# A change to a kernel

A Trainium2 kernel in raw Bass. Each change is traced through the code before it is run; then its result is given, and at the end why.

## The inputs

From the reference program:

~~~python
kernel_name = 'mk_xattn_ffn_d1_seqx_r2_a729a8'
~~~

The reference program's inputs, by name, type and shape:

~~~text
x: float32 [8, 1024, 512]
ctx_768: float32 [8, 64, 384]
L0_xattn_Wq: float32 [512, 512]
L0_xattn_bq: float32 [512]
L0_xattn_Wk: float32 [384, 512]
L0_xattn_bk: float32 [512]
L0_xattn_Wv: float32 [384, 512]
L0_xattn_bv: float32 [512]
L0_xattn_Wo: float32 [512, 512]
L0_xattn_bo: float32 [512]
L0_ffn_W1: float32 [512, 2048]
L0_ffn_b1: float32 [2048]
L0_ffn_quantum_phases: float32 [2048]
L0_ffn_quantum_weights_real: float32 [2048]
L0_ffn_quantum_weights_imag: float32 [2048]
L0_ffn_W2: float32 [2048, 512]
L0_ffn_b2: float32 [512]
~~~

## The kernel

This version passes the check below. Parts that the changes do not touch are left out, as marked.

~~~python
from contextlib import ExitStack
import math
import numpy as np
import concourse.bass as bass
from concourse import mybir
F32 = mybir.dt.float32
F32R = mybir.dt.float32r
I32 = mybir.dt.int32
ALU = mybir.AluOpType
ACT = mybir.ActivationFunctionType
AX_X = mybir.AxisListType.X
P = 128
BANKS, BANK = 8, 512
B, N, C = 8, 1024, 512
# ... lines 15 to 21 left out
TILES = B * N // TOK
TPB = N // TOK
NB = TOK // P
KC = C // P
# ... lines 26 to 34 left out
FFN_PAIRS = TILES // 2
PLAIN = 2
# ... lines 37 to 54 left out
LAG_A = 2
# ... lines 56 to 58 left out
LATE_STAGE = STAGE + NB
ACTS = LAG_B + 1
XBUFS = 2
O_BUFS = 7
STEPS_A = GROUPS + LAG_A + NB
# ... lines 64 to 69 left out
GUARDED = TILES - 2
# ... lines 71 to 107 left out
def xattn_ffn(nc, x, ctxt, wq, bq, wk, bk, wv, bv, wo, bo, w1, b1, phases, w_real, w_imag,
              w2, b2, out, x1_dram, k_dram, v_dram, u_dram, turn_dram, w1s, w2s):
    x_rows = x.rearrange("b (t n p) c -> (b t) p n c", n=NB, p=P)
    x1_rows = x1_dram.rearrange("(t n p) c -> t p n c", n=NB, p=P)
    out_rows = out.rearrange("b (t n p) c -> (b t) p n c", n=NB, p=P)
    stack = ExitStack()
    with stack:
        def sem(name):
            return stack.enter_context(nc.semaphore(name))
        def sems(name, n):
            return [sem(f"{name}{i}") for i in range(n)]
        def sbuf(where, name, shape, dt=F32):
            return where.enter_context(nc.sbuf_tensor(name, shape, dt))
# ... lines 121 to 141 left out
        bo_row = sbuf(stack, "bo_row", [P, C])
        x_sb = [sbuf(stack, f"x_sb{i}", [P, NB, C]) for i in range(XBUFS)]
# ... lines 144 to 210 left out
        b2_row = sbuf(pb, "b2_row", [P, C])
# ... lines 212 to 216 left out
        ctx_in, kw_in, vw_in, par_in, b2_in = (sem(n) for n in ("ctx_in", "kw_in", "vw_in", "par_in", "b2_in"))
        bk_in, bv_row_in, bo_in = (sem(n) for n in ("bk_in", "bv_row_in", "bo_in"))
        rows_half = sem("rows_half")
        a_turned, a_moved, a_back = sem("a_turned"), sems("a_moved", 2), sems("a_back", 2)
# ... lines 221 to 224 left out
        kt_stored = sems("kt_stored", KC)
        quarters_in, kbd_in = sems("quarters_in", KC), sems("kbd_in", PAIRS)
# ... lines 227 to 229 left out
        vbd_in = sems("vbd_in", PAIRS)
# ... lines 231 to 233 left out
        x_in = sems("x_in", XBUFS)
        first_in = sems("first_in", NB)
        res_in, x1_stored = sems("res_in", NB), sems("x1_stored", NB)
        out_stored, last_stored = sems("out_stored", XBUFS), sem("last_stored")
        weights_in = sems("weights_in", W1_SLOTS)
        wq_in, wo_in, w1_in = weights_in[:KC], weights_in[KC:], weights_in
        stage_in = sems("stage_in", STAGE) + kt_stored
        w_hi_done, w_lo_done = sem("w_hi_done"), sem("w_lo_done")
# ... lines 242 to 248 stand in the diff
        top_done, shift_done, exp_done = sem("top_done"), sem("shift_done"), sem("exp_done")
        total_done, inv_done, prob_done = sem("total_done"), sem("inv_done"), sem("prob_done")
        pt_psum, pt_hi_done, pt_lo_done = sem("pt_psum"), sem("pt_hi_done"), sem("pt_lo_done")
        o_psum, o_hi_done, o_lo_done = sem("o_psum"), sem("o_hi_done"), sem("o_lo_done")
        y_psum, y_done = sem("y_psum"), sem("y_done")
# ... lines 254 to 259 left out
        c12_done, c21_done, c22_done, hid_done = (sem(n) for n in ("c12_done", "c21_done", "c22_done", "hid_done"))
        turns_done, whole_done, frac_done = sem("turns_done"), sem("whole_done"), sem("frac_done")
        sin_done, wave_done = sem("sin_done"), sem("wave_done")
        act_hi_done, act_lo_done = sem("act_hi_done"), sem("act_lo_done")
        f_psum, rows_psum, y2_done = sem("f_psum"), sem("rows_psum"), sem("y2_done")
# ... lines 265 to 272 stand in the diff
            ffn_chunks += [("w2", f)] + [("w1", HALF1 + f)] * (f < FC - HALF1)
        FFN_CHUNKS = len(ffn_chunks)
        w1_split = {f: SPLIT0 + n + 1 for n, (kind, f) in enumerate(ffn_chunks) if kind == "w1"}
        w2_split = {f: SPLIT0 + n + 1 for n, (kind, f) in enumerate(ffn_chunks) if kind == "w2"}
        def chunk_source(n):
# ... lines 278 to 284 left out
        def staged(n):
            late = (n - HALF1) // LATE_STAGE + 1
            return 16 * (n // STAGE + 1 if n < HALF1 else late + (HALF1 // STAGE if stage_slot(n) < STAGE else 1))
# ... lines 288 to 301 left out
        def pair_summed(j):
            p, rest = divmod(j - SUMS_AT, SUMS_EACH)
            return p if 0 <= p < FP and not rest else None
        def x_loads(T):
            return 16 * ((T + 1) // XBUFS - (T >= TILES and T % XBUFS == 0))
        def stats_blocks(i):
            if i < 2:
                return i + 1, range(NB)
            t, n = divmod(i, KC)
            return t + 2, half_blocks(n) if t and n < 2 and t + 2 < TILES else range(0)
        def scaled_tile(i):
            T = i // KC + 2
# ... lines 314 to 319 stand in the diff
            return range(part * NB // 2, (part + 1) * NB // 2)
        SQ = 32
        moved_out = turn_dram.rearrange("h b j a y -> h a j b y")
        moved_in = turn_dram.rearrange("h b j a y -> h (b j) (a y)").rearrange("h p (q x) -> h p q x", q=KC * NB)
        kt_squares = kt[:].bitcast(F32).rearrange("p g s c -> p (g s c)")
        def rows_to_turn(T, half):
            return x_sb[T % XBUFS][:, 2 * half:2 * half + 2, :].rearrange("p n (k b j) -> p k b n j", k=KC, b=NB)
# ... lines 327 to 330 left out
        def x_flat(T):
            return x_sb[T % XBUFS][:].rearrange("p n c -> p (n c)")
# ... lines 333 to 358 left out
        def chain_at(i, kind):
            return PLAIN * FC + 4 * i + kind
        def first_half(T, c):
            return 2 * FC * T + c
        def second_half(T, c):
            return 2 * FC * T + FC + c
        def plain_hid(j):
# ... lines 366 to 373 stand in the diff
                t, f = divmod(j, FC)
                order.append(("chunk", j))
                if f >= LAG_B:
                    order.append(("second", j - LAG_B))
# ... lines 378 to 392 left out
        def sum_parts(p):
            parts = sum_raw[:, p % 2].rearrange("p f (c x) -> p f c x", c=2)
            a11, a12, a21, a22 = (parts[:, f, c] for f in range(2) for c in range(2))
            return ((sums[:, 1], a21, a22, ALU.add), (sums[:, 2], a11, a21, ALU.subtract),
                    (sums[:, 0], sums[:, 1], a11, ALU.subtract), (sums[:, 3], a12, sums[:, 0], ALU.subtract))
        def add_parts(engine, p):
            for n, (to, a, b, op) in enumerate(sum_parts(p)):
# ... lines 400 to 402 left out
                elif n > 1:
# ... lines 404 to 407 left out
        def _(sp):
            def load_chunk(n):
                if STAGE <= n < HALF1 + STAGE:
                    sp.wait_ge(w_lo_done, SPLIT0 + n - STAGE + 1)
                elif n >= HALF1 + LATE_STAGE:
                    sp.wait_ge(w_lo_done, SPLIT0 + n - LATE_STAGE + 1)
                sp.dma_start(as_chunk(n, stage_row(n)), chunk_source(n)).then_inc(stage_in[stage_slot(n)], 16)
            def load_x(t):
                if t >= XBUFS:
                    sp.wait_ge(xt_lo_done, KC * (t - XBUFS + 1))
                sp.dma_start(x_sb[t % XBUFS][:], x_rows[t]).then_inc(x_in[t % XBUFS], 16)
# ... lines 419 to 432 left out
            def place_first_keys(g):
                sp.wait_ge(kt_lo_done, g + 1)
                sp.wait_ge(kbd_zeroed, 1)
                for h in range(HG):
                    rows, cols = slice(h * D, (h + 1) * D), slice(h * KEYS, (h + 1) * KEYS)
                    sp.dma_start(kbd[rows, g, :, cols].bitcast(F32), kt[rows, g % 2, :, 0:KEYS].bitcast(F32))\
                        .then_inc(kbd_first[g], 16)
            def place_keys(b, pair):
                groups = slice(2 * pair, 2 * pair + 2)
# ... lines 442 to 445 left out
                for h in range(HG):
                    rows, cols = slice(h * D, (h + 1) * D), slice(h * KEYS, (h + 1) * KEYS)
# ... lines 448 to 453 left out
            def place_values(b, pair):
# ... lines 455 to 460 left out
                for half in range(2):
                    places = vbd[half * KEYS:(half + 1) * KEYS, pair].bitcast(F32).rearrange("p s g (j c) -> p (s g j) c", j=PAIRS)
                    cols = slice(half * D, (half + 1) * D)
                    values = v_dram[b][:, pair].rearrange("k s (q c) -> k (s q) c", c=2 * D)
                    sp.dma_start(places[:, :, cols], values[:, :, cols]).then_inc(vbd_in[pair], 16)
            def store_part(half, n):
# ... lines 467 to 470 left out
                cols = slice(part * 2 * P, (part + 1) * 2 * P)
                sp.dma_start(w1s[half * FP // 2:(half + 1) * FP // 2, PRODUCTS.index(name), :, cols].rearrange("g p x -> p g x"),
                             w1_half[:, :, f, part, c * 2 * P:(c + 1) * 2 * P].bitcast(F32)).then_inc(parts_stored[half], 16)
            for blk in range(NB):
                sp.dma_start(x_sb[0][:, blk, :], x_rows[0][:, blk, :]).then_inc(first_in[blk], 16)
# ... lines 476 to 499 left out
            sp.dma_start(bo_row[:], bo.partition_broadcast(P)).then_inc(bo_in, 16)
# ... lines 501 to 509 left out
            for n in range(TILES * NB):
                t, blk = divmod(n, NB)
# ... lines 512 to 530 left out
                sp.dma_start(x1_rows[t][:, blk, :], res[:, blk, :]).then_inc(x1_stored[blk], 16)
                if 0 < n < TILES * NB - NB + 1:
                    t1, blk1 = divmod(n + NB - 1, NB)
                    sp.wait_ge(x1_stored[blk1], 16 * t1)
                    sp.dma_start(res[:, blk1, :], x_rows[t1][:, blk1, :]).then_inc(res_in[blk1], 16)
                if blk == NB - 1 and t < HALF1:
                    load_chunk(STAGE + t)
                if blk == NB - 1 and HALF1 <= t < HALF1 + 2 * len(W1_PARTS):
# ... lines 539 to 544 stand in the diff
                    sp.dma_start(x_sb[1][:], x1_rows[1]).then_inc(x_in[1], 16)
            def rows_out(T, half):
                w = turned_at(T)
                sp.wait_ge(a_turned, 2 * w + half + 1)
                sp.wait_ge(a_back[half], 16 * w)
# ... lines 550 to 556 left out
            def load_w1(n):
                if n >= W1_SLOTS:
                    sp.wait_ge(prod, n - W1_SLOTS + 1)
                elif n == 0:
# ... lines 561 to 565 left out
                pair, m = divmod(n % (NP * FP), NP)
# ... lines 567 to 590 left out
            def load_rows(T):
                if T == PLAIN:
                    sp.wait_ge(xt_psum, KC * (TURNED + 1))
                elif T == PLAIN + 1:
                    sp.wait_ge(xt_lo_done, KC * (TILES + 2))
                else:
# ... lines 597 to 610 stand in the diff
                sp.dma_start(out_rows[T], acc[:, T % 2]).then_inc(out_stored[T % 2], 16)
            load_rows(2)
            sp.wait_ge(last_done, 2)
            for blk in range(NB):
                sp.wait_ge(x1_stored[blk], 16 * TILES)
            for n in later_chunks(1):
                load_chunk(n)
            for j in range(PLAIN * FC):
# ... lines 619 to 622 left out
                if j == 2:
                    sp.dma_start(b2_row[:], b2.partition_broadcast(P)).then_inc(b2_in, 16)
# ... lines 625 to 639 left out
                if pair_summed(j - 2) is not None:
# ... lines 641 to 658 left out
            for T in range(1, FFN_PAIRS):
                more = T + 1 < FFN_PAIRS
                for kind, at, name in events(T):
                    if kind == "product":
# ... lines 663 to 675 left out
                        if name == "P7" and p in (5, 7) and more:
                            for half in range(2):
                                rows_back(2 * T + 2 + (p == 7), half)
                    else:
                        if at + W2_SLOTS < 2 * FC * FFN_PAIRS:
                            load_w2(at + W2_SLOTS)
                        for p, s, half in ((3, 0, 0), (4, 0, 1), (5, 1, 0), (6, 1, 1)):
                            if more and at == first_half(T, 2 * p - 1):
# ... lines 684 to 686 left out
                        if more and at == second_half(T, 7):
# ... lines 688 to 698 left out
        def _(pool):
# ... lines 700 to 717 left out
            def values_to_lo(n):
                pool.wait_ge(vn_hi_done, n + 1)
                pool.tensor_tensor(v_parts[:, :, 1, :], by_pair(v_sb[:, n, :]), v_parts[:, :, 0, :].bitcast(F32), ALU.subtract)\
                    .then_inc(vn_lo_done, 1)
            def q_to_lo(i):
# ... lines 723 to 739 stand in the diff
                pool.wait_ge(par_step, done + 1)
                pool.tensor_scalar(tmp, tmp, ROUND, None, ALU.subtract).then_inc(par_step, 1)
                pool.wait_ge(par_step, done + 2)
                for n, two_pi_part in enumerate((PI_A, PI_B, PI_C)):
                    pool.tensor_scalar(part, tmp, -two_pi_part, None, ALU.mult).then_inc(par_step, 1)
                    pool.wait_ge(par_step, done + 3 + 2 * n)
                    pool.tensor_tensor(dst, dst if n else src, part, ALU.add).then_inc(par_step, 1)
# ... lines 747 to 749 left out
            pool.tensor_scalar(red[:, 2, :], red[:, 1, :], math.pi / 2, None, ALU.add).then_inc(par_step, 1)
# ... lines 751 to 757 left out
            pool.tensor_tensor(red[:, 2, :], red[:, 6, :], red[:, 1, :], ALU.add).then_inc(par_step, 1)
# ... lines 759 to 761 left out
            def scale_rows(i):
                if i:
                    pool.wait_ge(inv_done, i)
                    rows = prob[:, (i - 1) % SCORE_BUFS]
                    pool.tensor_tensor(rows, rows, inv[:, (i - 1) % 2, :].unsqueeze(2)
                                       .to_broadcast([P, NB * HG, KEYS]), ALU.mult).then_inc(prob_done, 1)
            for i in range(GROUPS + 1):
                if i:
# ... lines 770 to 773 left out
                    pool.tensor_tensor(halves[:], rows[:, :, 0:KEYS // 2], rows[:, :, KEYS // 2:KEYS], ALU.add)\
# ... lines 775 to 781 left out
                if i < GROUPS:
                    pool.wait_ge(top_done, i + 1)
                    rows = prob[:, i % SCORE_BUFS]
                    pool.tensor_tensor(rows, rows, top[:, i % 2, :].unsqueeze(2).to_broadcast([P, NB * HG, KEYS]),
                                       ALU.subtract).then_inc(shift_done, 1)
                if i + 1 < GROUPS and i not in (KC, KC + 1):
                    q_to_lo(i + 1)
                if scales_last(i):
# ... lines 790 to 795 stand in the diff
                        pool.tensor_tensor(wo_lo[:, k, :], res[:, k, :], wo_hi[:, k, :].bitcast(F32), ALU.subtract)\
                            .then_inc(w_lo_done, 1)
            pool.wait_ge(nan_count, 4)
            count = pool.alloc_register("rows_without_nan")
            pool.reg_load(count, ok_count[0:1, 0:1])
# ... lines 801 to 805 left out
            def added(instruction):
                instruction.then_inc(fix_add, 1)
                fixed[1] += 1
                pool.wait_ge(fix_add, fixed[1])
            def stored(rows, tile):
                pool.dma_start(rows, tile).then_inc(fix_out, 16)
                fixed[2] += 1
                pool.wait_ge(fix_out, 16 * fixed[2])
            def uniform(n, rows, tile, u_row, room, b):
# ... lines 815 to 820 stand in the diff
                    added(pool.tensor_scalar(room.bitcast(I32), room, 0.0, None, ALU.is_equal))
                    added(pool.tensor_tensor(row.bitcast(I32), row.bitcast(I32), room.bitcast(I32), ALU.mult))
                stored(rows(x1_rows), tile)
            def spoil(t):
                rows, outs, u_row = x_sb[0][:], x_sb[1][:], temps[:, 0, 0:C]
# ... lines 826 to 828 left out
                added(pool.tensor_tensor(rows, rows, u_row.unsqueeze(1).to_broadcast([P, NB, C]), ALU.add))
                added(pool.tensor_scalar(rows, rows, 0.0, None, ALU.mult))
                width = C
                while width > 1:
                    width //= 2
                    added(pool.tensor_tensor(rows[:, :, 0:width], rows[:, :, 0:width], rows[:, :, width:2 * width], ALU.add))
                added(pool.tensor_tensor(outs, outs, rows[:, :, 0:1].to_broadcast([P, NB, C]), ALU.add))
                stored(out_rows[t], outs)
            def fold(tile, room, width, adds, moves):
                while width > 1:
# ... lines 839 to 842 left out
                    pool.tensor_tensor(tile[0:width], tile[0:width], room[0:width], ALU.add).then_inc(mean_step, 1)
# ... lines 844 to 846 left out
            def mean_outputs():
                tile, room, adds, moves = x_sb[0], x_sb[1], 0, 0
                u_quads = u_dram.rearrange("(h b) c -> h b c", b=NB)
                pool.wait_ge(vn_stored, 16 * (B // 2))
                for quad in range(B // NB):
# ... lines 852 to 857 left out
                    pool.tensor_tensor(tile[0:KEYS], tile[0:KEYS], room[0:KEYS], ALU.add).then_inc(mean_step, 1)
# ... lines 859 to 877 left out
                for quad in range(B // NB):
                    for b in range(NB):
                        pool.tensor_tensor(tile[:], weights, means[:, :, NB * quad + b].unsqueeze(2).to_broadcast([P, KC, C]),
                                           ALU.mult).then_inc(mean_step, 1)
                        pool.wait_ge(mean_step, adds + 1)
                        pool.tensor_tensor(tile[:, 0:2, :], tile[:, 0:2, :], tile[:, 2:4, :], ALU.add).then_inc(mean_step, 1)
                        pool.wait_ge(mean_step, adds + 2)
                        pool.tensor_tensor(room[:, b, :], tile[:, 0, :], tile[:, 1, :], ALU.add).then_inc(mean_step, 1)
                        adds += 3
                        pool.wait_ge(mean_step, adds)
                    adds, moves = fold(room, tile, P, adds, moves)
                    pool.dma_start(u_quads[quad:quad + 1], room[0:1]).then_inc(mean_moved, 16)
                    moves += 1
                    pool.wait_ge(mean_moved, 16 * moves)
# ... lines 892 to 912 stand in the diff
                            t // TPB)
            pool.memset(ones[:], 1.0).then_inc(last_done, 1)
            for j in range(FC + HALF1):
                pool.wait_ge(turns_done, j + 1)
                if j == 3:
# ... lines 918 to 946 stand in the diff
            with pool.If_ne(count, P):
                for s in range(2):
                    pool.wait_ge(out_stored[s], 16 * (FFN_PAIRS - s))
                pool.wait_ge(last_stored, 16 * NB)
# ... lines 951 to 953 left out
        def _(act):
# ... lines 955 to 968 left out
            def layer_rows(T, blocks, half_done=None):
                if 0 < T < TILES:
                    act.wait_ge(x_in[T % XBUFS], x_loads(T))
                act.wait_ge(shift_rows_done, T + 1)
                for n in blocks:
                    rows = x_sb[T % XBUFS][:, n, :]
                    last = act.activation(rows, rows, ACT.Identity, bias=shift_rows[:, T % 2, n:n + 1],
                                          scale=rstd[:, T % 2, n:n + 1])
                last.then_inc(xn_done if NB - 1 in blocks or T == 0 else half_done, 1)
# ... lines 978 to 998 left out
            act.wait_ge(first_in[0], 16)
# ... lines 1000 to 1027 left out
            for i in range(GROUPS + LAG_A):
                t, g = divmod(i, KC)
                late = i - LAG_A
# ... lines 1031 to 1046 left out
                if late >= 0:
                    for j in range(PAIRS):
                        act.wait_ge(pt_psum, late * PAIRS + j + 1)
                        if late and j == 0:
                            act.wait_ge(o_psum, late)
# ... lines 1052 to 1075 left out
                if late >= 0:
                    act.wait_ge(o_psum, late + 1)
                    if late >= O_BUFS:
                        act.wait_ge(y_psum, NB * ((late - O_BUFS) // KC + 1))
                    act.activation(o_hi[:, late % O_BUFS, :], psum[:, o_bank(i), :], ACT.Copy).then_inc(o_hi_done, 1)
# ... lines 1081 to 1093 left out
            def operand_hi(T, j):
# ... lines 1095 to 1098 left out
                elif name == "B22":
# ... lines 1100 to 1105 left out
                elif slot_of(j) < 2:
                    act.wait_ge(h_psum, PLAIN * FC)
# ... lines 1108 to 1136 left out
            def keep_p1(i):
                act.wait_ge(prod, at_prod(i, "P1"))
                if i == 0:
                    act.wait_ge(act_lo_done, PLAIN * FC - 2)
                act.wait_ge(v_done, i)
                act.activation(p1_sb[:], psum[:, BANK_OF["P1"], :], ACT.Copy).then_inc(p1_done, 1)
            def turn(i, kind):
# ... lines 1144 to 1148 left out
                elif kind == 1:
                    act.wait_ge(c21_done, i + 1)
                    source, shift = hid[:, 1, :], p_shift[:, 2 * p + 1:2 * p + 2]
                elif kind == 2:
# ... lines 1153 to 1169 left out
            def positive(e):
                T, r = divmod(e, 2 * FC)
# ... lines 1172 to 1176 left out
                elif r < FC:
# ... lines 1178 to 1183 left out
            for j in range(PLAIN * FC):
# ... lines 1185 to 1200 left out
                if j == 0:
                    for blk in range(NB):
                        act.wait_ge(x1_stored[blk], 16 * TILES)
# ... lines 1204 to 1206 left out
                if pair_summed(j) is not None:
# ... lines 1208 to 1211 left out
            j = PLAIN * FC
# ... lines 1213 to 1217 left out
            for T in range(1, FFN_PAIRS):
                more = T + 1 < FFN_PAIRS
                for p in range(FP):
# ... lines 1221 to 1229 left out
                    for at, s, half in ((3, 0, 0), (3, 0, 1), (5, 1, 0), (5, 1, 1)):
                        if more and p == at:
# ... lines 1232 to 1243 left out
                for c in range(SWEPT if more else FC):
                    if c + 2 < FC:
                        positive(second_half(T, c + 2))
                    if more and c in XT_AT:
                        operand_hi(T + 1, XT_AT.index(c))
        @block.vector
        def _(dve):
            def layer_stats(T, blocks):
                if T and T < TILES:
                    dve.wait_ge(x_in[T % XBUFS], x_loads(T))
                if T >= 2:
# ... lines 1255 to 1265 stand in the diff
                if NB - 1 in blocks:
                    dve.wait_ge(stats_raw, NB * (T + 1))
                    for n in range(NB):
                        last = dve.bn_aggr(mv[:, T % 2, n, :], stats[:, T % 2, n, :])
                    last.then_inc(stats_done, 1)
                    dve.wait_ge(stats_done, T + 1)
                    dve.tensor_scalar(var_eps[:, T % 2, :], mv[:, T % 2, :, 1], EPS, None, ALU.add)\
                        .then_inc(eps_done, 1)
            def layer_shift(T):
                dve.wait_ge(rstd_done, T + 1)
                dve.scalar_tensor_tensor(out=shift_rows[:, T % 2, :], in0=mv[:, T % 2, :, 0], scalar=-1.0,
                                         in1=rstd[:, T % 2, :], op0=ALU.mult, op1=ALU.mult)\
                    .then_inc(shift_rows_done, 1)
# ... lines 1279 to 1294 left out
            def turn_late_rows(T, half):
# ... lines 1296 to 1301 left out
                if T >= 2 * PLAIN:
# ... lines 1303 to 1313 left out
            dve.wait_ge(shift_rows_done, 1)
            for n in range(1, NB):
                last = dve.tensor_scalar(x_sb[0][:, n, :], x_sb[0][:, n, :], rstd[:, 0, n:n + 1],
                                         shift_rows[:, 0, n:n + 1], ALU.mult, ALU.add)
# ... lines 1318 to 1322 left out
            def keys_to_lo(g):
                dve.wait_ge(kt_hi_done, g + 1)
                dve.scalar_tensor_tensor(out=kt[:, g % 2, 1, :], in0=psum[:, K_BANKS[g], :], scalar=bk_sb[:, g:g + 1],
                                         in1=kt[:, g % 2, 0, :].bitcast(F32), op0=ALU.add, op1=ALU.subtract)\
                    .then_inc(kt_lo_done, 1)
            def values_rows(n):
# ... lines 1329 to 1331 left out
                dve.tensor_tensor(v_sb[:, n, :], psum[:, V_BANKS[n], :], bv_row[:], ALU.add).then_inc(vn_done, 1)
# ... lines 1333 to 1353 left out
            def o_to_lo(i):
                late = i - LAG_A
                if 1 <= late <= GROUPS:
                    dve.wait_ge(o_hi_done, late)
                    slot = (late - 1) % O_BUFS
# ... lines 1359 to 1384 left out
            def pt_to_lo(i):
                late = i - LAG_A
                if 0 <= late < GROUPS:
                    for j in range(PAIRS):
                        dve.wait_ge(pt_hi_done, late * PAIRS + j + 1)
                        dve.tensor_tensor(pt_lo[:, j, :], psum[:, pt_bank(i, j), :], pt_hi[:, j, :].bitcast(F32),
                                          ALU.subtract).then_inc(pt_lo_done, 1)
            def output_row(i):
                n = i - LAG_A - KC
                if 0 <= n < TILES * NB:
                    dve.wait_ge(res_in[n % NB], 16 * (n // NB + 1))
                    dve.wait_ge(y_psum, n + 1)
                    dve.tensor_tensor(res[:, n % NB, :], psum[:, y_bank(i), :], res[:, n % NB, :], ALU.add)\
                        .then_inc(y_done, 1)
            for i in range(STEPS_A):
                t, g = divmod(i, KC)
# ... lines 1401 to 1409 left out
                elif has_burst(i - 1):
# ... lines 1411 to 1416 left out
                elif i == KC:
# ... lines 1418 to 1423 left out
                elif i == KC + 1:
# ... lines 1425 to 1431 left out
                elif i == KC + 2:
# ... lines 1433 to 1437 left out
                elif turns_both(i):
# ... lines 1439 to 1444 left out
                elif i == GROUPS - 1:
# ... lines 1446 to 1465 left out
                if i < GROUPS:
                    T, blocks = stats_blocks(i)
                    if len(blocks):
                        layer_stats(T, blocks)
# ... lines 1470 to 1514 left out
            def sum_u(i):
# ... lines 1516 to 1519 left out
                dve.scalar_tensor_tensor(out=late_hid[:, 2 * p, :], in0=psum[:, BANK_OF["P6"], :],
                                         scalar=par[:, 3, 2 * p:2 * p + 1], in1=p1_sb[:], op0=ALU.add, op1=ALU.add)\
                    .then_inc(u_done, 1)
            def sum_v(i):
# ... lines 1524 to 1526 left out
                dve.scalar_tensor_tensor(out=late_hid[:, 2 * p + 1, :], in0=psum[:, BANK_OF["P7"], :],
                                         scalar=par[:, 3, 2 * p + 1:2 * p + 2], in1=p1_sb[:], op0=ALU.add, op1=ALU.add)\
# ... lines 1529 to 1536 left out
            def hidden_22(i):
# ... lines 1538 to 1541 left out
                dve.tensor_tensor(rows, psum[:, BANK_OF["P5"], :], rows, ALU.add).then_inc(c22_done, 1)
            def hidden_12(i):
# ... lines 1544 to 1547 left out
                dve.tensor_tensor(rows, psum[:, BANK_OF["P3"], :], rows, ALU.add).then_inc(c12_done, 1)
# ... lines 1549 to 1552 left out
            def wave(q):
                if q < PLAIN * FC:
                    f, rows = q % FC, plain_hid(q)
                    dve.wait_ge(hid_done, q + 1)
                else:
                    i, kind = divmod(q - PLAIN * FC, 4)
                    f = 2 * (i % FP) + (kind in (1, 2))
                    if kind == 0:
                        dve.wait_ge(hid_done, PLAIN * FC + i + 1)
                    rows = hid[:, kind, :] if kind < 2 else late_hid[:, f, :]
                dve.wait_ge(sin_done, q + 1)
                dve.scalar_tensor_tensor(out=rows, in0=frac[:, q % 2, :], scalar=gain[:, f:f + 1], in1=rows,
                                         op0=ALU.mult, op1=ALU.add).then_inc(wave_done, 1)
# ... lines 1566 to 1572 left out
            def add_outputs(T):
                for n in range(NB):
                    if T >= PLAIN:
                        dve.wait_ge(out_added[T % 2], 16 * (T // 2))
                    else:
                        dve.wait_ge(acc_biased, 2 * T + n // 2 + 1)
                    if n < NB - 1:
                        dve.wait_ge(rows_psum, (NB - 1) * T + n + 1)
                    else:
# ... lines 1582 to 1596 stand in the diff
            def operand_sum(T, name):
                j = OPERAND_SUMS.index(name)
                if name == "T1":
                    for half in range(2):
                        dve.wait_ge(a_back[half], 16 * (turned_at(2 * T + 1) + 1))
# ... lines 1602 to 1614 left out
            dve.scalar_tensor_tensor(out=red[:, 0, :], in0=red[:, 0, :], scalar=1.0, in1=red[:, 2, :], op0=ALU.mult,
                                     op1=ALU.add).then_inc(par_step, 1)
# ... lines 1617 to 1620 left out
            for j in range(PLAIN * FC):
# ... lines 1622 to 1629 left out
                    wave(j - 1)
                fraction(j)
                if j in (1, 2):
                    layer_stats(TILES + 1, half_blocks(j - 1))
                if j == 3:
# ... lines 1635 to 1642 stand in the diff
                    layer_shift(TILES + 2)
                if j in (11, 12):
                    turn_late_rows(2, j - 11)
# ... lines 1646 to 1652 stand in the diff
                if j in (22, 23):
                    turn_late_rows(3, j - 22)
                if j:
                    positive_lo(j - 1)
                if j == 0:
                    for blk in range(NB):
                        dve.wait_ge(x1_stored[blk], 16 * TILES)
# ... lines 1660 to 1662 left out
                if pair_summed(j) is not None:
# ... lines 1664 to 1671 left out
            j = PLAIN * FC
# ... lines 1673 to 1677 left out
            for T in range(1, FFN_PAIRS):
                more = T + 1 < FFN_PAIRS
                for p in range(FP):
# ... lines 1681 to 1692 left out
                    if more and p in (3, 5):
# ... lines 1694 to 1699 left out
                    if more and p in (1, 2):
                        layer_stats(TILES + 2 * T + 2, half_blocks(p - 1))
                    if more and p in (3, 4):
                        turn_late_rows(2 * T + 2, p - 3)
                        layer_stats(TILES + 2 * T + 3, half_blocks(p - 3))
                    if more and p in (5, 6):
# ... lines 1706 to 1718 left out
                for c in range(SWEPT if more else FC):
                    if c + 2 < FC:
                        positive_lo(second_half(T, c + 2))
                    if more and c in XT_AT:
                        operand_lo(T + 1, XT_AT.index(c))
                    if more and c in T_SUMS_AT:
                        operand_sum(T + 1, OPERAND_SUMS[T_SUMS_AT.index(c)])
                if not more:
                    add_outputs(2 * T + 1)
        @block.tensor
        def _(pe):
# ... lines 1730 to 1734 left out
            def transposes(T, k, bank):
                for blk in range(NB):
                    m = pe.transpose(psum[:, bank, blk * P:(blk + 1) * P],
                                     x_sb[T % XBUFS][:, blk, k * P:(k + 1) * P], ident[:])
                m.then_inc(xt_psum, 1)
            def queries(i):
                t, g = divmod(i, KC)
                for k in range(KC):
# ... lines 1743 to 1746 left out
                    cols = slice(g * P, (g + 1) * P)
# ... lines 1748 to 1750 left out
            def keys(g):
                cols = slice(g * P, (g + 1) * P)
# ... lines 1753 to 1759 left out
            def values(n):
                rows = slice(n * P, (n + 1) * P)
# ... lines 1762 to 1782 left out
            for i in range(STEPS_A):
                t, g = divmod(i, KC)
                late = i - LAG_A
                if i < GROUPS:
# ... lines 1787 to 1789 left out
                    elif t % TPB == 0 and g % 2 == 0:
                        pe.wait_ge(kbd_in[g // 2], 16 * HG * (t // TPB))
                    for blk in range(NB):
                        half, at = divmod(blk, BANK // SG)
                        if i and at == 0:
                            pe.wait_ge(square_done, S_BANKS * (i - 1) + half + 1)
                        toks = slice(blk * P, (blk + 1) * P)
# ... lines 1797 to 1800 left out
                if 0 <= late < GROUPS:
                    pe.wait_ge(prob_done, late + 1)
                    for j in range(PAIRS):
                        if late == 0:
                            pe.wait_ge(kt_lo_done, 3) if j else pe.wait_ge(vn_done, 2)
                        elif has_burst(i - 1):
                            pe.wait_ge(xt_lo_done, KC * (t + 1) + j + 1)
                        elif j == 0 and late >= 2:
                            pe.wait_ge(o_lo_done, late - 1)
                        else:
                            pe.wait_ge(pt_lo_done, PAIRS * late - 1)
                        for blk in range(NB):
                            heads = slice(blk * HG + 2 * j, blk * HG + 2 * j + 2)
                            m = pe.transpose(psum[:, pt_bank(i, j), blk * P:(blk + 1) * P],
                                             prob[:, late % SCORE_BUFS, heads, :].rearrange("p h k -> p (h k)"),
                                             ident[:])
                        m.then_inc(pt_psum, 1)
                if i + 1 < GROUPS:
                    if i == 1:
                        pe.wait_ge(kt_lo_done, 2)
                    elif late == 0:
                        pe.wait_ge(vn_done, 3)
                    elif has_burst(i - 1):
                        pe.wait_ge(xt_lo_done, KC * (t + 1) + 3)
                    elif late > 0:
                        pe.wait_ge(pt_lo_done, PAIRS * late)
                    queries(i + 1)
                if has_burst(i):
# ... lines 1829 to 1834 left out
                    pe.wait_ge(pt_lo_done, PAIRS * late + 1)
# ... lines 1836 to 1843 left out
                elif i == 1:
                    pe.wait_ge(vn_done, 1)
                elif i == V_STEPS[3]:
# ... lines 1847 to 1850 left out
                n = i - LAG_A - KC
                if 0 <= n < TILES * NB:
# ... lines 1853 to 1856 left out
                    elif i == GROUPS + LAG_A:
                        pe.wait_ge(pt_lo_done, PAIRS * GROUPS)
                    elif i > GROUPS + LAG_A:
                        pe.wait_ge(o_lo_done, GROUPS)
                    toks = slice(n % NB * P, (n % NB + 1) * P)
# ... lines 1862 to 1868 left out
                if 0 <= late < GROUPS:
                    lt, lg = divmod(late, KC)
# ... lines 1871 to 1874 left out
                    elif i == V_STEPS[3] + 1:
                        pe.wait_ge(vn_done, 4)
                    elif i > LAG_A + KC:
                        pe.wait_ge(y_done, i - LAG_A - KC)
                    for j in range(PAIRS):
                        pe.wait_ge(pt_lo_done, PAIRS * late + j + 1)
# ... lines 1881 to 1886 left out
            def chunk(j):
                t, f = divmod(j, FC)
# ... lines 1889 to 1899 left out
            def strassen(i, name):
# ... lines 1901 to 1904 left out
                if name == "P1":
                    pe.wait_ge(hid_done, PLAIN * FC + i)
                elif name == "P6" and i:
                    pe.wait_ge(v_done, i)
                elif name == "P4" and i:
                    pe.wait_ge(c21_done, i)
                elif name == "P5" and i:
                    pe.wait_ge(c12_done, i)
                elif name == "P2":
                    pe.wait_ge(p1_done, i + 1)
                elif name == "P7":
                    pe.wait_ge(u_done, i + 1)
                elif name == "P3":
                    pe.wait_ge(c22_done, i + 1)
                w, to, x_t = w1_ring[:, n % W1_SLOTS], psum[:, BANK_OF[name], :], xo[:, slot_of(j)]
                for k in range(2):
                    cols = slice(k * P, (k + 1) * P)
# ... lines 1922 to 1924 left out
            def second(e):
# ... lines 1926 to 1934 left out
                for blk in range(NB):
                    if c == 0 and e:
                        pe.wait_ge(y2_done, NB * (e // FC - 1) + blk + 1)
                    toks = slice(blk * P, (blk + 1) * P)
# ... lines 1939 to 1958 left out
def kernel(x, ctx_768, L0_xattn_Wq, L0_xattn_bq, L0_xattn_Wk, L0_xattn_bk, L0_xattn_Wv, L0_xattn_bv, L0_xattn_Wo,
# ... lines 1960 to 1975 left out
    for name, a in laid_out.items():
        a = np.ascontiguousarray(a)
        arrays[f"in_{name}"] = a
        args.append(nc.dram_tensor(f"in_{name}", a.shape, mybir.dt.from_np(a.dtype), kind="ExternalInput").ap())
    out = nc.dram_tensor("out", (B, N, C), F32, kind="ExternalOutput").ap()
    x1_dram = nc.dram_tensor("x1_dram", (B * N, C), F32, kind="Internal").ap()
# ... lines 1982 to 1990 left out
~~~

## The check

Each version is built for the chip and then run in the instruction-level simulator with its race detector on. The run must end, and the outputs must be finite and agree with the reference within bounds. A version can fail by a data race, a semaphore race, a deadlock, NaN or inf, wrong values, a read of memory that it has not written, or a refusal by the build. The simulator fills memory that was never written with NaN and refuses most reads of bytes that still belong to an earlier tile.

## Change 1, to the kernel above

~~~diff
--- before.py
+++ after.py
@@ -242,7 +242,6 @@
         stats_done, eps_done, rstd_done, xn_done = (sem(n) for n in ("stats_done", "eps_done", "rstd_done", "xn_done"))
         stats_raw, shift_rows_done = sem("stats_raw"), sem("shift_rows_done")
         q_full_done, halves_done = sem("q_full_done"), sem("halves_done")
-        x1_whole = sem("x1_whole")
         xt_psum, xt_hi_done, xt_lo_done = sem("xt_psum"), sem("xt_hi_done"), sem("xt_lo_done")
         q_psum, q_hi_done, q_lo_done = sem("q_psum"), sem("q_hi_done"), sem("q_lo_done")
         s_psum, clip_done, square_done = sem("s_psum"), sem("clip_done"), sem("square_done")
@@ -265,8 +264,8 @@
         w2_stored, parts_stored, sums_stored = sems("w2_stored", W2_SLOTS), sems("parts_stored", 2), sems("sums_stored", 2)
         sum_raw_in, sums_done, sum_hi_done, sum_lo_done = sems("sum_raw_in", 2), sem("sums_done"), sem("sum_hi_done"), sem("sum_lo_done")
         t_done, xo_hi_done, xo_lo_done = sem("t_done"), sem("xo_hi_done"), sem("xo_lo_done")
-        acc_in, acc_biased, b2_biased = sems("acc_in", 2), sem("acc_biased"), sem("b2_biased")
-        rows_added, out_added = sems("rows_added", 2), sems("out_added", 2)
+        acc_in, acc_biased = sems("acc_in", 2), sem("acc_biased")
+        x1_biased, out_added = sem("x1_biased"), sems("out_added", 2)
         SPLIT0 = 2 * KC
         ffn_chunks = [("w1", f) for f in range(HALF1)]
         for f in range(FC):
@@ -314,6 +313,9 @@
             return 1 if i == 1 else T if i % KC == KC - 1 and T < TILES else None
         def half_rows(part):
             return slice(part * NB // 2, (part + 1) * NB // 2)
+        def biased_tile(i):
+            t, late = divmod(i - LAG_A - 2 * KC - 1, KC)
+            return t if t >= 0 and not late else None
         def by_pair(row):
             return row.rearrange("p (g c) -> p g c", g=2)
         def half_blocks(part):
@@ -366,8 +368,6 @@
             return p1_sb[:] if j % 3 == 2 else hid[:, j % 3, :]
         def turned_at(T):
             return TURNED_TILES + T - 1
-        def whole_rows(T, half):
-            return NB + 2 * (T - 1) + half + 1
         def plain_events():
             order = []
             for j in range(PLAIN * FC):
@@ -539,6 +539,7 @@
                     store_part(0, t - HALF1)
                 if n == NB * GUARDED + 1:
                     sp.wait_ge(guard_done, 1)
+                    sp.wait_ge(x1_biased, 16 * 2)
                     sp.wait_ge(xt_lo_done, KC * TILES)
                     for blk1 in range(NB):
                         sp.dma_start(x_sb[0][:, blk1, :], x1_rows[0][:, blk1, :]).then_inc(first_in[blk1], 16)
@@ -597,14 +598,14 @@
                     sp.wait_ge(xo_lo_done, NP * (T // 2 - 2) + (NP if T % 2 else OPERANDS.index("T4") + 1))
                 if T >= GUARDED:
                     sp.wait_ge(last_done, 2)
-                    for blk in range(NB):
-                        sp.wait_ge(x1_stored[blk], 16 * TILES)
+                sp.wait_ge(x1_biased, 16 * (T + 1))
                 sp.dma_start(x_sb[T % 2][:], x1_rows[T]).then_inc(x_in[T % 2], 16)
             def load_acc(T):
                 if T >= 2:
                     sp.wait_ge(out_stored[T % 2], 16 * (T // 2))
                 elif T == 1:
                     sp.wait_ge(w_lo_done, SPLIT0 + FFN_CHUNKS)
+                sp.wait_ge(x1_biased, 16 * (T + 1))
                 sp.dma_start(acc[:, T % 2], x1_rows[T]).then_inc(acc_in[T % 2], 16)
             def store_acc(T):
                 sp.wait_ge(y2_done, NB * (T + 1))
@@ -723,17 +724,11 @@
                 pool.wait_ge(q_hi_done, i + 1)
                 pool.tensor_tensor(q_lo[:, i % 2, :], q_full[:], q_hi[:, i % 2, :].bitcast(F32), ALU.subtract)\
                     .then_inc(q_lo_done, 1)
-            def add_first_bias(n):
-                pool.wait_ge(first_in[n], 32)
-                if n == 0:
-                    pool.wait_ge(bo_in, 16)
-                pool.tensor_tensor(x_sb[0][:, n, :], x_sb[0][:, n, :], bo_row[:], ALU.add).then_inc(x1_whole, 1)
-            def add_row_bias(T, half):
-                blocks = slice(half * NB // 2, (half + 1) * NB // 2)
-                pool.wait_ge(x_in[T % 2], x_loads(TILES + T))
-                rows = x_sb[T % 2][:, blocks, :]
-                pool.tensor_tensor(rows, rows, bo_row[:].unsqueeze(1).to_broadcast([P, NB // 2, C]), ALU.add)\
-                    .then_inc(x1_whole, 1)
+            def add_bias_rows(t):
+                for blk in range(NB):
+                    pool.wait_ge(x1_stored[blk], 16 * (t + 1))
+                pool.dma_start(x1_rows[t], bo_row[:].unsqueeze(1).to_broadcast([P, NB, C]), accum_op=ALU.add)\
+                    .then_inc(x1_biased, 16)
             rsqrt(0)
             def reduce_phase(dst, src, tmp, part, done):
                 pool.tensor_scalar(tmp, src, 1.0 / TWO_PI, ROUND, ALU.mult, ALU.add).then_inc(par_step, 1)
@@ -790,6 +785,10 @@
                     scale_rows(i)
                 if has_burst(i):
                     rsqrt(scaled_tile(i + 1))
+                if biased_tile(i) == 0:
+                    pool.wait_ge(bo_in, 16)
+                if biased_tile(i) is not None:
+                    add_bias_rows(biased_tile(i))
                 for k in WO_BY_POOL:
                     if WO_STEPS[k] == i:
                         pool.wait_ge(w_hi_done, KC + k + 1)
@@ -815,6 +814,7 @@
                 loaded(tile, rows(x_rows))
                 loaded(u_row, u_dram[b].partition_broadcast(P))
                 added(pool.tensor_tensor(tile, tile, u_row.unsqueeze(1).to_broadcast([P, tile.shape[1], C]), ALU.add))
+                added(pool.tensor_tensor(tile, tile, bo_row[:].unsqueeze(1).to_broadcast([P, tile.shape[1], C]), ALU.add))
                 for blk in range(tile.shape[1]):
                     row = tile[:, blk, :]
                     added(pool.tensor_scalar(room, row, 0.0, None, ALU.mult))
@@ -892,21 +892,16 @@
             with pool.If_ne(count, P):
                 pool.wait_ge(xt_lo_done, KC * TILES)
                 mean_outputs()
-                for blk in range(NB):
-                    pool.wait_ge(x1_stored[blk], 16 * GUARDED)
+                pool.wait_ge(x1_biased, 16 * GUARDED)
                 for t in range(GUARDED):
                     uniform(t, lambda x: x[t], x_sb[0][:], x_sb[1][:, 0, :], x_sb[1][:, 1, :], t // TPB)
             pool.memset(ones[:], 1.0).then_inc(guard_done, 1)
-            for n in range(NB):
-                add_first_bias(n)
             rsqrt(TILES)
-            pool.wait_ge(shift_rows_done, TILES + 1)
-            for half in range(2):
-                add_row_bias(1, half)
+            for t in range(GUARDED, TILES):
+                add_bias_rows(t)
             spare = kt[:].bitcast(F32).rearrange("p g s c -> p (g s) c")
             with pool.If_ne(count, P):
-                for blk in range(NB):
-                    pool.wait_ge(x1_stored[blk], 16 * TILES)
+                pool.wait_ge(x1_biased, 16 * TILES)
                 for m in range((TILES - GUARDED) * NB):
                     t, blk = GUARDED + m // NB, m % NB
                     uniform(GUARDED + m, lambda x: x[t][:, blk:blk + 1, :], spare[:, 0:1, :], spare[:, 1, :], spare[:, 2, :],
@@ -918,29 +913,20 @@
                     rsqrt(TILES + 1)
                 if j == 4:
                     pool.wait_ge(b2_in, 16)
-                    pool.tensor_tensor(b2_row[:], b2_row[:], bo_row[:], ALU.add).then_inc(b2_biased, 1)
-                    pool.wait_ge(b2_biased, 1)
                 if pair_summed(j) is not None:
                     add_parts(pool, pair_summed(j))
                 if j == 9:
                     rsqrt(TILES + 2)
                 if j == 20:
                     rsqrt(TILES + 3)
-            def add_row_bias_by_dma(T):
-                pool.wait_ge(x_in[T % 2], x_loads(TILES + T))
-                pool.dma_start(x_sb[T % 2][:], bo_row[:].unsqueeze(1).to_broadcast([P, NB, C]), accum_op=ALU.add)\
-                    .then_inc(rows_added[T % 2], 16)
             def add_last_bias_by_dma(T):
                 pool.wait_ge(acc_in[T % 2], 16 * (T // 2 + 1))
                 pool.dma_start(acc[:, T % 2], b2_row[:].unsqueeze(1).to_broadcast([P, NB, C]), accum_op=ALU.add)\
                     .then_inc(out_added[T % 2], 16)
             for T in range(1, FFN_PAIRS):
                 more = T + 1 < FFN_PAIRS
-                if more:
-                    add_row_bias_by_dma(2 * T + 2)
                 add_last_bias_by_dma(2 * T)
                 if more:
-                    add_row_bias_by_dma(2 * T + 3)
                     rsqrt(TILES + 2 * T + 2)
                     rsqrt(TILES + 2 * T + 3)
                 add_last_bias_by_dma(2 * T + 1)
@@ -1255,11 +1241,9 @@
                     dve.wait_ge(shift_rows_done, T - 1)
                 for n in blocks:
                     if T == TILES:
-                        dve.wait_ge(x1_whole, n + 1)
-                    elif T > TILES + PLAIN + 1:
-                        dve.wait_ge(rows_added[T % 2], 16 * ((T - TILES) // 2 - 1))
+                        dve.wait_ge(first_in[n], 32)
                     elif T > TILES:
-                        dve.wait_ge(x1_whole, whole_rows(T - TILES, n // 2))
+                        dve.wait_ge(x_in[T % 2], x_loads(T))
                     if T == 0:
                         dve.wait_ge(first_in[n], 16)
                     dve.bn_stats(stats[:, T % 2, n, :], x_sb[T % XBUFS][:, n, :]).then_inc(stats_raw, 1)
@@ -1582,15 +1566,10 @@
                         dve.wait_ge(f_psum, FC * (T + 1))
                     rows = acc[:, T % 2, n, :]
                     dve.tensor_tensor(rows, psum[:, Y2_BANK + n, :], rows, ALU.add).then_inc(y2_done, 1)
-            def add_row_bias(T, half):
-                dve.wait_ge(x_in[T % 2], x_loads(TILES + T))
-                rows = x_sb[T % 2][:, half_rows(half), :]
-                dve.tensor_tensor(rows, rows, bo_row[:].unsqueeze(1).to_broadcast([P, NB // 2, C]), ALU.add)\
-                    .then_inc(x1_whole, 1)
             def add_last_bias(T, half):
                 dve.wait_ge(acc_in[T % 2], 16 * (T // 2 + 1))
                 if T == 0:
-                    dve.wait_ge(b2_biased, 1)
+                    dve.wait_ge(b2_in, 16)
                 rows = acc[:, T % 2, half_rows(half), :]
                 dve.tensor_tensor(rows, rows, b2_row[:].unsqueeze(1).to_broadcast([P, NB // 2, C]), ALU.add)\
                     .then_inc(acc_biased, 1)
@@ -1635,8 +1614,6 @@
                     layer_shift(TILES + 1)
                 if j in (5, 6):
                     turn_late_rows(1, j - 5)
-                if j in (6, 7):
-                    add_row_bias(2, j - 6)
                 if j in (7, 8):
                     layer_stats(TILES + 2, half_blocks(j - 7))
                 if j == 9:
@@ -1646,7 +1623,6 @@
                 if j in (13, 14):
                     add_last_bias(0, j - 13)
                 if j in (18, 19):
-                    add_row_bias(3, j - 18)
                     layer_stats(TILES + 3, half_blocks(j - 18))
                 if j == 20:
                     layer_shift(TILES + 3)
~~~

### Trace

1. Hunks in order.
- Semaphores: `x1_whole`, `b2_biased` and `rows_added` go. One `x1_biased` arrives.
- `biased_tile(i)` is new; `whole_rows` goes.
- SP waits `x1_biased` 32 before reloading `x1_rows[0]` and `x1_rows[1]`.
- `load_rows` and `load_acc` wait `16 * (T + 1)`; the `x1_stored` waits of `load_rows` go.
- Pool: `add_first_bias` and `add_row_bias` become `add_bias_rows(t)`, an accumulating DMA of `bo_row` into `x1_rows[t]`.
- Pool loop: `add_bias_rows` is called at chosen steps.
- `uniform` adds `bo_row`.
- Pool tail: the guard waits 16*GUARDED, tiles 14 and 15 are biased, and the second guard waits 16*TILES.
- Pool FFN: the b2+bo sum and `add_row_bias_by_dma` go.
- DVE: the stats waits become `first_in[n]` 32 and `x_in`. `add_row_bias` and its calls go. `add_last_bias` waits `b2_in`.

2. Constants. NB = 4 and KC = 4. TILES = 8*1024/512 = 16, GUARDED = 14 and LAG_A = 2. GROUPS is not printed, but the tile-group arithmetic `divmod(i, KC)` with `late < GROUPS` gives 64. `biased_tile(i)` is divmod(i-11, 4), so tile t comes at i = 11+4t. Tile 0 is at 11, tile 7 at 39 and tile 13 at 63. The loop runs to i = 64, so tiles 0..13 are issued there and 14 and 15 after it. Every tile is biased once.

3. Does Pool block the pipeline? The last row of tile t is n = 4t+3, which DVE forms at i = n+6 = 4t+9. Pool waits for it at 4t+11, after its own work for that step. PE and DVE at step 4t+9 use `prob_done` of late = 4t+7, which Pool gave earlier. SP then stores after that row. Some of SP's lines there are left out, but the printed ones need no later Pool step. No cycle shows.

4. The tail. SP at n = 57 needs `guard_done`. Pool signals it after tile 13, whose rows end at n = 55, so they are already stored. Pool then does `rsqrt(16)`, and waits for the stores of n = 56..63, which SP makes after its n = 57 block. `rsqrt(16)` needs statistics of tile 0's rows, which SP loads in that block. `last_done` follows. The order is consistent.

5. Are the values right? Rows in `x1_rows` now hold x + y + bo, and both readers, `x_sb` and `acc`, take that. `b2_row` no longer contains bo, so the output adds bo once. In the rare branch, `uniform` rebuilds the tile from x and u, adds bo, and overwrites after the bias DMAs. Its wait of 16*14 = 224 is the full count of everything issued then, and 256 likewise later.

6. The DVE waits. For T = 16, `first_in[n]` gets one load at the start and one reload, so 32. For T = 17, x_loads = 16*9 = 144, which is tiles 1,3,..,15 (8 loads) plus the reload. For T = 18, 16*(9-1) = 128, tiles 2..14 (7) plus one. `b2_in` has one load, so 16 is full. These close.

7. Is the DMA legal? It accumulates fp32 to fp32 and is issued from Pool. The Trainium skill's DMA section places accumulation on SWDGE only. The source broadcast repeats, which is allowed, and the destination names each element once. Its prior writer is the store of x1, and the issuing engine waits for all four `x1_stored[blk]` at 16*(t+1). On each of those semaphores, SP waits for the previous store before the res reload that precedes the next store, so those counts are unambiguous. Reading `bo_row` is covered by `bo_in` 16 at tile 0.

8. Question: is `x1_biased` unambiguous too? `add_bias_rows(t)` does
`.then_inc(x1_biased, 16)`
and on ordinary inputs Pool does not wait on it before the next call. The next call's waits concern only `x1_stored`, i.e. SP's stores of tile t+1. Those stores depend on `y_done` and `res_in`, never on bias DMA t. The only Pool waits on `x1_biased` stand inside `pool.If_ne(count, P)`, the branch not taken on ordinary inputs. So tile 0's DMA at i = 11 and tile 1's at i = 15 can be in flight together, and up to 14 more can follow.

9. Does the single Pool queue order them? The Trainium skill's DMA section states that two DMAs through one engine or queue are not ordered in completion, that the 16 engines finish independently, and that two DMAs in flight sharing a semaphore let an intermediate threshold pass early. It asks for a semaphore per in-flight slot. The time between issues, four steps, makes overlap unlikely but creates no edge.

10. Which waits use intermediate thresholds? SP at n = 57: `sp.wait_ge(x1_biased, 16 * 2)`. By then `guard_done` shows that Pool has issued 14 increments of 16, total 224. Any two of them reach 32, tiles 2 and 3 for instance, while DMA 0 need not have landed. `guard_done` comes from a memset after the branch, which does not wait for DMAs. The following `xt_lo_done` wait says nothing of them. Then SP reads `x1_rows[0]`, which DMA 0 reads and writes. The same holds at `load_rows(2)` with 48 and at `load_acc(0)` with 16. Only T = 15, with 256, needs every increment.

11. Did the removed code have this form? `rows_added` had two semaphores by parity, each reused only after a chain through the next load of that slot. `out_added` keeps that: `load_acc` waits `out_stored[T % 2]`, which follows the additions of the earlier tile. `x1_whole` was incremented by compute instructions. So the new semaphore is the first printed one with intermediate thresholds over unchained DMAs.

12. Removed waits. `load_rows` no longer waits for the stores of tiles 14 and 15, and 16*(T+1) for T = 14 is 240, which again is not the full 256. `last_done` 2 remains, which for the bias DMAs proves issue only on ordinary inputs. The second half of `add_row_bias` ordering on `x_sb` is gone together with its writes, so nothing is left to order there.

13. Weighing. Arithmetic, counts and order of engines hold. The exposed point is SP's wait for 32 on `x1_biased`, which increments from any of 14 unchained DMAs may satisfy. That is a property of the program on every schedule, while a stale read of `x1_rows[0]` occurs only on some. The expectation is a semaphore race report at this wait. A clean run is possible if the checker treats one Pool queue as completing in order.

Verdict before the run: it fails with a semaphore race (chance of passing: 27 in 100).

### Result

The version failed with a semaphore race.

~~~text
SemaphoreRace: SP (I-765) waits for semaphore $250 x1_biased >= 32, which can be met by Pool (I-2976) (incremented it to 16), Pool (I-3020) (incremented it to 32) and also by Pool (I-3501) (incremented it to 208), Pool (I-3540) (incremented it to 224): on hardware the wait may pass after either.
~~~

## Trying a fix

Step 10 found this: SP's wait `x1_biased >= 32` after `guard_done`, with Pool's increments to 16 and 32 the intended ones and those to 208 and 224 belonging to tiles 12 and 13. Steps 8 and 9 give the missing link: no bias DMA waits for the previous one.

~~~diff
--- before.py
+++ after.py
@@ -726,4 +726,6 @@
                     .then_inc(q_lo_done, 1)
             def add_bias_rows(t):
+                if t:
+                    pool.wait_ge(x1_biased, 16 * t)
                 for blk in range(NB):
                     pool.wait_ge(x1_stored[blk], 16 * (t + 1))
~~~

Bias DMA t is now issued only after increments 1 to t have all landed, so each increment beyond a threshold is ordered after the ones it counts. That covers 32, every `16 * (T + 1)` and 224. The new waits need only DMAs already issued, so they add no cycle. `x1_biased` still totals 256. The remaining risk is a second fault behind this one, in the removed `x1_whole` waits or the DRAM accumulation. Chance of passing: 86 in 100.

The patched version passed the check.

The run confirms that the chained count removes the race; it does not show what a chip does, where the patched version was not run. The patch cures the fault and keeps the whole change. It gives up the overlap of successive bias DMAs: Pool waits for one to land before it issues the next.

## Why change 1 failed

The deciding rule is in the Trainium skill's DMA page: DMAs on one queue are not ordered in completion, and in-flight DMAs that share a semaphore can satisfy a threshold early. Before the change, `bo_row` was added in SBUF, to the tiles of `x_sb` under `x1_whole` or the two `rows_added` semaphores and to `b2_row` under `b2_biased`, so no reader of `x1_rows` depended on a bias DMA. By the skill page a chip could be harmed: SP could read `x1_rows[0]` or `x1_rows[1]` before the bias is fully added. The time between issue and read probably makes it rare, but it is no ordering, and no run on a chip is shown.

The trace in hindsight. The verdict before the run was right. Steps 8 to 10 decided it. One side step is false. Step 4 says "the stores of n = 56..63, which SP makes after its n = 57 block"; the stores of n = 56 and n = 57 stand before that block, and only 58 to 63 follow it. Its conclusion that the order is consistent is unaffected. Step 2 inferred GROUPS = 64, and step 3 admitted left-out SP lines; the pass of the patched version supports the absence of a deadlock, legal operands and correct bias arithmetic in the simulator.

To carry over. When DMAs share a counting semaphore and a consumer waits for less than the total, check that each increment that the wait does not count is ordered after the wait or after the increments that it counts. A wait of the issuing engine for the earlier count before each new DMA gives that order, and a separate semaphore for each DMA in flight avoids the need for it. Waits on the DMAs' inputs give it only where those inputs themselves follow the earlier DMA's completion or the consumer's wait.
